# A change to a kernel

A Trainium2 kernel in raw Bass. Each change is traced through the code before it is run; then its result is given, and at the end why.

## The inputs

From the reference program:

~~~python
kernel_name = 'mk_recurrent_d1_jaxref_r8_9545c3'
~~~

The reference program's inputs, by name, type and shape:

~~~text
L0_attn_qkv: float32 [2, 1024, 256]
L0_attn_in_proj: float32 [768, 256]
L0_attn_in_proj_bias: float32 [768]
L0_attn_out_w: float32 [256, 256]
L0_attn_out_b: float32 [256]
L0_attn_alibi_slopes: float32 [16]
L0_ffn_w_norm: float32 [256]
L0_ffn_w_router: float32 [256, 32]
L0_ffn_w_gate: float32 [32, 256, 176]
L0_ffn_w_up: float32 [32, 256, 176]
L0_ffn_w_down: float32 [32, 176, 256]
L0_ffn_sw_gate: float32 [256, 704]
L0_ffn_sw_up: float32 [256, 704]
L0_ffn_sw_down: float32 [704, 256]
L0_ffn_w_shared_gate: float32 [256, 1]
~~~

## The kernel

This version passes the check below. Parts that the changes do not touch are left out, as marked.

~~~python
from contextlib import ExitStack
import concourse.bass as bass
from concourse import mybir
F32 = mybir.dt.float32
BF16 = mybir.dt.bfloat16
I32 = mybir.dt.int32
U32 = mybir.dt.uint32
ALU = mybir.AluOpType
ACT = mybir.ActivationFunctionType
AX_X = mybir.AxisListType.X
P = 128
B, S, D = 2, 1024, 256
T = B * S
NT = T // P
NQ = S // P
KC = D // P
H = 16
# ... lines 18 to 26 left out
LN_SLOPE = -0.6931471805599453 / (1 << 23)
LN_BASE = 0.6931471805599453 * (127 - 0.0430)
LN_EPS, RMS_EPS = 1e-5, 1e-6
UNITS = B * H
SLOTS = 4
SPLIT_ROWS = 6 * DH
SHIFT = SPLIT_ROWS
ROWS = SHIFT + 3 + 12
# ... lines 35 to 47 stand in the diff
    return s * (s + 1) // 2 * P
def build(nc, x, in_proj, in_b, out_w, out_b, slopes, w_norm, w_router, w_gate, w_up, w_down,
          sw_gate, sw_up, sw_down, w_sg, out):
    ctx = ExitStack()
    with ctx:
        def sb(name, shape, dt=F32):
            return ctx.enter_context(nc.sbuf_tensor(name, shape, dt))
        def sem(name):
            return ctx.enter_context(nc.semaphore(name))
# ... lines 57 to 60 left out
        slot_table = dram("slot_table", (CAP * E, 4), I32)
        q_parts = dram("q_parts", (3, B * D, S), BF16)
        k_parts = dram("k_parts", (3, B * D, S), BF16)
        q_alibi = dram("q_alibi", (UNITS, 15, S), BF16)
        k_alibi = dram("k_alibi", (UNITS, 15, S), BF16)
        att_rows = dram("att_rows", (B * D, S))
        XN = sb("XN", [P, NT, D])
        STACKS = sb("STACKS", [P, 2 * SLOTS, S], BF16)
# ... lines 69 to 74 left out
        VS = sb("VS", [P, UNITS, NQ * DH])
# ... lines 76 to 85 left out
        QS = [STACKS[:, r, :] for r in range(SLOTS)]
# ... lines 87 to 104 left out
        IDB = sb("IDB", [P, P], BF16)
# ... lines 106 to 141 left out
        DI = sb("DI", [P, TOPK, NT], I32)
        RWS = sb("RWS", [P, NT, TOPK, 4], I32)
        TI = sb("TI", [P, E, 4], I32)
        TABS = sb("TABS", [P, E * 4], I32)
        TS = sb("TS", [P, KC, NT])
        XS = sb("XS", [P, KC, B, NQ])
        XS2 = sb("XS2", [P, KC, B, NQ])
# ... lines 149 to 159 stand in the diff
        XET = sb("XET", [P, KC, P])
        IDX = sb("IDX", [P, SLOTS, 4], I32)
        RT = sb("RT", [P, BLK])
        HE = sb("HE", [FE, 2, CAP])
# ... lines 164 to 168 left out
        PSB = ctx.enter_context(nc.psum_tensor("PSB", [P, 8, 512], F32))
        psf = PSB[:, :, :].rearrange("p a n -> p (a n)")
# ... lines 171 to 207 left out
        stack_loaded = [sem(f"stack_loaded{r}") for r in range(SLOTS)]
        expert_loaded = [sem(f"expert_loaded{r}") for r in range(SLOTS)]
        p1_ready = sem("p1_ready")
        max_ready = sem("max_ready")
        exp1_done = sem("exp1_done")
        p2_ready = sem("p2_ready")
        exp2_done = sem("exp2_done")
# ... lines 215 to 219 left out
        seed_ready = sem("seed_ready")
        seed_exp = sem("seed_exp")
        c_chain = sem("c_chain")
        c_parts_ready = sem("c_parts_ready")
        c_rows_ready = sem("c_rows_ready")
        aux_ready = [sem(f"aux_ready{b}") for b in range(2)]
        shared_out = sem("shared_out")
        tanh_ready = sem("tanh_ready")
        silu_chain = sem("silu_chain")
        silu_done = sem("silu_done")
# ... lines 230 to 244 left out
        def bank(n):
            return PSB[:, n % 8, :]
        class Link:
            def __init__(self, eng, semaphore):
                self.eng, self.semaphore, self.n = eng, semaphore, 0
            def __call__(self, ins):
                self.n += 1
                ins.then_inc(self.semaphore, 1)
                self.eng.wait_ge(self.semaphore, self.n)
        def hold(eng, semaphore, count):
            eng.wait_ge(semaphore, count)
            eng.sem_inc(held, 1)
        def unit(it, k, per=1, add=0):
            return it * (SLOTS * per) + (per * k + add)
# ... lines 259 to 279 stand in the diff
                return ye_ready, unit(it, k, 1, 1)
            if task != GU and k % SLOTS == 3:
# ... lines 282 to 294 stand in the diff
            x_t = x.rearrange("b (t p) d -> p (b t) d", p=P)
            for g in range(4):
                sp.dma_start(XN[:, 4 * g:4 * g + 4, :], x_t[:, 4 * g:4 * g + 4, :]).then_inc(x_loaded[g], 16)
            sp.dma_start(INW, in_proj.rearrange("(a p) d -> p a d", p=P)).then_inc(w_loaded, 16)
# ... lines 299 to 318 left out
            for b in range(B):
                qa = q_alibi[b * H:(b + 1) * H, 3:15].rearrange("h (p r) s -> h p r s", r=4)
                ka = k_alibi[b * H:(b + 1) * H, 3:15].rearrange("h (p r) s -> h p r s", r=4)
                for dst, r, src in ((qa, 0, None), (qa, 2, None), (ka, 1, None), (ka, 3, None),
                                    (ka, 0, 0), (ka, 2, 1), (qa, 1, 2), (qa, 3, 3)):
                    source = SROW if src is None else \
# ... lines 325 to 348 left out
            def load_unit(u_head, u, slot):
                for dst, rows in ((QS, q_parts), (KS, k_parts)):
                    one = (rows[:, bass.ds(u_head, DH), :])
                    t = dst[slot]
                    if dst is QS:
# ... lines 354 to 356 left out
                    for r, part in plan:
                        sp.dma_start(t[r * DH:(r + 1) * DH, :], one[part]).then_inc(stack_loaded[slot], 16)
                sp.dma_start(QS[slot][SHIFT:ROWS, :], q_alibi[bass.ds(u, 1)].rearrange("a r s -> (a r) s"))\
                    .then_inc(stack_loaded[slot], 16)
                sp.dma_start(KS[slot][SHIFT:ROWS, :], k_alibi[bass.ds(u, 1)].rearrange("a r s -> (a r) s"))\
                    .then_inc(stack_loaded[slot], 16)
# ... lines 363 to 370 left out
            def phase(it, k):
                hold(sp, p2_ready, unit(it, k, NQ))
                bank_, before = aux(it, k - 1, DN)
                hold(sp, aux_ready[bank_], before + 1)
                load_unit(unit(it, k, DH, 3 * DH), unit(it, k, 1, 3), (k + 3) % SLOTS)
                store_heads(it, k - 1)
            def store_heads(it, k):
                hold(sp, o_evacuated, unit(it, k, 1, 1))
# ... lines 379 to 385 left out
            with sp.Fori(0, UNITS // SLOTS - 1) as it:
                for k in range(1, SLOTS + 1):
                    phase(it, k)
            for k in range(SLOTS):
                store_heads(UNITS // SLOTS - 1, k)
            for r in range(SLOTS):
                sp.wait_ge(o_stored[r], 64 * (UNITS // SLOTS + 1))
            sp.dma_start(ATTS, att_rows.rearrange("(b a p) t -> p b a t", b=B, p=P)).then_inc(fin_loaded, 16)
            sp.wait_ge(pv_done, UNITS * NQ)
            sp.dma_start(X, x_t).then_inc(fin_loaded, 16)
            sp.wait_ge(moe_added, 16 * UNITS)
# ... lines 397 to 403 left out
        def _(pe):
# ... lines 405 to 417 left out
            for base, src_t, ready in ((XN0, XN, xn_ready), (XF0, XF, xf_ready)):
                for g in range(8):
                    o = begin(base + g)
                    pe.wait_ge(ready, 2 * g + 2)
# ... lines 422 to 476 left out
                                  start=(a == 0), stop=False)
                    ins = pe.matmul(oo, BVR[:, DH * h:DH * h + 2 * DH], CNT[:, :, c:NQ - c:NQ - 1 - 2 * c],
                                    start=False, stop=True)
# ... lines 480 to 499 stand in the diff
                    c1 = min(c0 + 512, w)
                    pe.matmul(psf[:, base + c0:base + c1], q, KS[slot][0:ROWS, c0:c1],
# ... lines 502 to 514 stand in the diff
                key = KS[slot][0:ROWS, j * P:(j + 1) * P]
                for c0 in range(0, w, 512):
                    c1 = min(c0 + 512, w)
                    pe.matmul(psf[:, base + c0:base + c1], key, QS[slot][0:ROWS, j * P + c0:j * P + c1],
                              start=True, stop=(c0 > 0), skip_group_check=True)
                pe.matmul(psf[:, base:base + P], IDB[:, :], MK[:, :],
                          start=False, stop=True, skip_group_check=True).then_inc(p2_ready, 1)
            def values(it, k, s):
                j = step_tile(s)
                par = k % 2
# ... lines 525 to 528 left out
                probs = PB[:, par, prob_offset(s):prob_offset(s) + (s + 1) * P].rearrange("p (t q) -> p t q", q=P)
                for c in (3, 2, 1, 0):
# ... lines 531 to 533 left out
                    o = PSB[32 * c:32 * c + 32, O_BANK, 0:2 * P].rearrange("p (t q) -> p t q", q=P)
                    v = VH[:, par, j, :]
                    if c >= j:
                        ins = pe.matmul(o, v, probs[:, c - j:far - j + 1:far - c, :],
                                        start=False, stop=(j == 0), skip_group_check=True)
                    else:
                        ins = pe.matmul(o[:, 1, :], v, probs[:, far - j, :],
# ... lines 541 to 561 stand in the diff
                for c in range(KC):
                    ins = pe.transpose(o[:, c * P:(c + 1) * P], XE[:, k % 2, c * P:(c + 1) * P], IDF[:, :])
                ins.then_inc(ready, 1)
            def expert_up(it, k, o, ready):
                slot = k % SLOTS
                pe.wait_ge(expert_loaded[slot], turn(it, k, SLOTS, 48, 48))
# ... lines 568 to 574 left out
                ins.then_inc(ready, 1)
            def expert_down(it, k, o, ready):
                slot = k % SLOTS
                pe.wait_ge(silu_done, silu(it, k, GU) + 1)
                for f in range(2):
                    ins = pe.matmul(o[:, 0:D], HE[:, f, :], WD[slot][:, f, :], start=(f == 0), stop=(f == 1))
                ins.then_inc(ready, 1)
            def shared(it, k, task, part, last):
                slot, which = k % SLOTS, 0 if task == SA else 1
                b, _ = aux(it, k, aux_index(task, last))
                o, ready = PSB[:, AUX + b, :], aux_ready[b]
                if part == 0:
                    aux_begin(it, k, task, last)
                if slot < 3:
                    ch = 2 * slot + which
                    m = FSZ[ch]
                    if ch == 0 and part == 0:
                        pe.wait_ge(block_ready, turn(it, k, SLOTS, 1, 1))
# ... lines 593 to 596 left out
                else:
                    if which == 0 and part == 0:
                        pe.wait_ge(silu_done, silu(it, k, GU))
                    for ch in range(3 * part, 3 * part + 3):
                        m = FSZ[ch]
                        ins = pe.matmul(o[:, 0:D], HS[0:m, ch, which * P:(which + 1) * P], SWD[0:m, ch, :],
# ... lines 603 to 637 stand in the diff
            expert_down(UNITS // SLOTS - 1, SLOTS - 1, *aux_begin(UNITS // SLOTS - 1, SLOTS - 1, DN, True))
            pe.wait_ge(fin_loaded, 48)
            pe.wait_ge(o_evacuated, UNITS)
            pe.wait_ge(exp2_done, UNITS * NQ)
            for g in range(NT // 2):
                for a in range(2):
                    t = 2 * g + a
                    b, tb = t // NQ, t % NQ
                    for c in range(KC):
                        ins = pe.matmul(PSB[:, g, a * D:(a + 1) * D], ATTS[:, b, c, tb * P:(tb + 1) * P],
# ... lines 648 to 650 left out
        def _(act):
            def task(n):
# ... lines 653 to 658 left out
            for m in range(3):
                n = W0 + m
                evacuate(n, WIT[:, :, 2 * m * P:(2 * m + 2) * P].rearrange("p c (a m) -> p a c m", a=2),
                         task(n).rearrange("p (a c m) -> p a c m", a=2, c=KC))
            evacuate(W0 + 3, OWT[:, :, :].rearrange("p c (a m) -> p a c m", a=2),
                     task(W0 + 3).rearrange("p (a c m) -> p a c m", a=2, c=KC))
# ... lines 665 to 673 left out
            for base, dst in ((XN0, XNT), (XF0, XFT)):
                for g in range(8):
                    n = base + g
                    evacuate(n, dst[:, :, 2 * g * P:(2 * g + 2) * P].rearrange("p c (a m) -> p a c m", a=2),
                             task(n).rearrange("p (a c m) -> p a c m", a=2, c=KC))
            for g in range(2):
                n = R0 + g
                evacuate(n, LG[:, 8 * g:8 * g + 8, :],
                         task(n).rearrange("p (t e) -> p t e", e=64)[:, :, 0:E + 1])
            def qk(b):
                for j in range(8):
                    n, i, m = (QK0 if b == 0 else QK1) + j, 8 * b + j, j % 4
                    o = task(n)
# ... lines 687 to 691 left out
            act.activation(LE[:, :, :], LS0[:, :, :], ACT.Exp).then_inc(router_exp, 1)
            act.activation(W4E[:, :, :], W4[:, :, :], ACT.Exp).then_inc(router_exp, 1)
            act.activation(SGE[:, :], LG[:, :, E], ACT.Tanh, scale=0.5).then_inc(router_exp, 1)
            qk(0)
            qk(1)
            o = task(U0)
            act.activation(UL[:, :, :].rearrange("p (b h) s -> p h b s", b=B),
# ... lines 699 to 708 stand in the diff
                base = P2_BANK[s] * 512
                if s == 0 and k >= 1:
                    act.wait_ge(pv_done, unit(it, k, NQ, 1 - NQ))
# ... lines 712 to 721 stand in the diff
                return PSB[:, AUX + b, :]
            def tanh_gate(it, k, a, task_, rows):
                z = silu_index(k, task_)
                o = aux_task(it, k, a)
                if z >= 2:
                    act.wait_ge(silu_done, silu(it, k, task_) - 1)
                act.activation(ET[0:rows, z % 2, :], o[0:rows, 0:BLK], ACT.Tanh, scale=0.5)\
                    .then_inc(tanh_ready, 1)
            def shared(it, k, a, task_):
                which = 0 if task_ == SA else 1
# ... lines 732 to 734 left out
                else:
                    o = aux_task(it, k, a)
                    t = turn(it, k, SLOTS, 2, which)
# ... lines 738 to 747 stand in the diff
                if k >= 1:
                    act.wait_ge(ye_free, unit(it, k))
# ... lines 750 to 777 stand in the diff
                act.wait_ge(fin_z, g + 1)
                e = XFT[:, :, :].rearrange("p c n -> p (c n)")[:, 512 * g:512 * (g + 1)]
                act.activation(e, XN[:, 2 * g:2 * g + 2, :].rearrange("p a d -> p (a d)"), ACT.Tanh, scale=0.5).then_inc(fin_e, 1)
        @block.vector
        def _(dve):
            link = Link(dve, dve_self)
            def root(stats, n):
                dve.wait_ge(sqrt_ready, n)
                link(dve.reciprocal(stats[:, 2, :], stats[:, 1, :]))
                link(dve.tensor_tensor(stats[:, 3, :], stats[:, 2, :], stats[:, 2, :], ALU.mult))
                link(dve.tensor_tensor(stats[:, 4, :], stats[:, 3, :], stats[:, 0, :], ALU.mult))
                link(dve.tensor_scalar(stats[:, 3, :], stats[:, 4, :], -0.5, 1.5, ALU.mult, ALU.add))
                link(dve.tensor_tensor(stats[:, 5, :], stats[:, 3, :], stats[:, 2, :], ALU.mult))
# ... lines 791 to 803 left out
            dve.tensor_scalar(NRM[:, 0, :], MV[:, :, 1], LN_EPS, None, ALU.add).then_inc(stat_ready, 1)
# ... lines 805 to 807 left out
            link(dve.tensor_tensor(SLR[:, 0:1], SL[:, :], SLB[:, 0:1], ALU.subtract))
            link(dve.tensor_copy(SLB[:, 1:2], SLR[:, 0:1]))
            link(dve.tensor_tensor(SLR[:, 1:2], SLR[:, 0:1], SLB[:, 1:2], ALU.subtract))
            link(dve.tensor_copy(SLB[:, 2:3], SLR[:, 1:2]))
            link(dve.tensor_copy(SLP[:, :], SLB[:, :]))
            for p in range(3):
                ins = dve.tensor_scalar(SROW[:, p, :], ONER, SLP[:, p:p + 1], None, ALU.mult)
# ... lines 815 to 818 left out
            for t in range(NT):
                dve.tensor_scalar(XN[:, t, :], XN[:, t, :], MV[:, t, 0:1], NRM[:, 5, t:t + 1],
                                  ALU.subtract, ALU.mult).then_inc(xn_ready, 1)
            dve.wait_ge(row_loaded, 80)
            link(dve.tensor_scalar(BQS[:, 0:2], BQK[:, 0:2], SCALE, None, ALU.mult))
            link(dve.tensor_copy(BQS[:, 2:4], BQK[:, 2:4]))
            dve.wait_ge(ss_ready, NT)
            dve.tensor_scalar(NR2[:, 0, :], SS[:, :], 1.0 / D, RMS_EPS, ALU.mult, ALU.add).then_inc(stat_ready, 1)
# ... lines 827 to 829 left out
            for t in range(NT):
                dve.scalar_tensor_tensor(out=XF[:, t, :], in0=XN[:, t, :], scalar=NR2[:, 5, t:t + 1],
                                         in1=WN[:, :], op0=ALU.mult, op1=ALU.mult).then_inc(xf_ready, 1)
# ... lines 833 to 838 left out
            link(dve.tensor_tensor(LS0[:, :, :], LG[:, :, 0:E], V8[:, :, 0:1].broadcast_to([P, NT, E]), ALU.subtract))
            link(dve.tensor_tensor(W4[:, :, :], V8[:, :, 0:TOPK], V8[:, :, 0:1].broadcast_to([P, NT, TOPK]),
                                   ALU.subtract))
# ... lines 842 to 856 left out
            link(dve.tensor_tensor(PROD[:, :, 0:2, :], OH[:, :, 0:2, :], OH[:, :, 2:4, :], ALU.add))
            link(dve.tensor_tensor(MB[:, :, :], PROD[:, :, 0, :], PROD[:, :, 1, :], ALU.add))
            link(dve.memset(MC[:, 0, :], 0.0))
            for t in range(1, NT):
                ins = dve.tensor_tensor(MC[:, t, :], MC[:, t - 1, :], MB[:, t - 1, :], ALU.add)
# ... lines 862 to 864 left out
            def qk_split(b):
                for j in range(8):
# ... lines 867 to 872 left out
                    link(dve.tensor_tensor(QV[r], QV[r], SPL[r][:, 0, :], ALU.subtract))
                    link(dve.tensor_copy(SPL[r][:, 1, :], QV[r]))
                    dve.tensor_tensor(SPL[r][:, 2, :], QV[r], SPL[r][:, 1, :], ALU.subtract).then_inc(split_ready, 1)
            dve.wait_ge(router_exp, 3)
            link(dve.tensor_reduce(ZS[:, :], LE[:, :, :], AX_X, ALU.add))
            link(dve.reciprocal(ZR[:, :], ZS[:, :]))
            dve.wait_ge(token_ids, 3)
            link(dve.tensor_tensor(RWS[:, :, :, 1].bitcast(F32), W4E[:, :, :],
                                   ZR[:, :].unsqueeze(2).broadcast_to([P, NT, TOPK]), ALU.mult))
            link(dve.tensor_scalar(SG[:, :], SGE[:, :], 0.5, 0.5, ALU.mult, ALU.add))
            pos = bank(POS0).rearrange("p (t e) -> p t e", e=E)
            dve.wait_ge(pro_ready[POS0 % 8], POS0 // 8 + 1)
            dve.tensor_tensor(PROD, OH, pos.unsqueeze(2).broadcast_to([P, NT, TOPK, E]), ALU.mult)\
                .then_inc(pro_free[POS0 % 8], 1)
            dve.wait_ge(pro_free[POS0 % 8], POS0 // 8 + 1)
            link(dve.tensor_reduce(PK[:, :, :], PROD, AX_X, ALU.add))
            link(dve.tensor_scalar(BAD[:, :, :], PK[:, :, :], float(CAP), float(CAP * E), ALU.is_ge, ALU.mult))
            link(dve.scalar_tensor_tensor(out=DST[:, :, :], in0=PK[:, :, :], scalar=float(E), in1=IDXF[:, :, :],
                                          op0=ALU.mult, op1=ALU.add))
            link(dve.tensor_tensor(DST2[:, :, :], DST[:, :, :], BAD[:, :, :], ALU.add))
# ... lines 893 to 896 left out
            link(dve.tensor_reduce(TS[:, :, :], XNT[:, :, :].rearrange("p c (t q) -> p c t q", q=P), AX_X, ALU.add))
            ts = TS[:, :, :].rearrange("p c (b t) -> p c b t", b=B)
            link(dve.memset(XS[:, :, :, NQ - 1], 0.0))
            for t in reversed(range(NQ - 1)):
                link(dve.tensor_tensor(XS[:, :, :, t], XS[:, :, :, t + 1], ts[:, :, :, t + 1], ALU.add))
            dve.tensor_scalar(XS2[:, :, :, :], XS[:, :, :, :], FLOOR, None, ALU.mult).then_inc(tsum_ready, 1)
            qk_split(1)
            dve.wait_ge(alibi_stored, 16 * 10 * B)
            for g in range(8):
                n = V0 + g
                dve.wait_ge(pro_ready[n % 8], n // 8 + 1)
                for a in range(2):
                    t = 2 * g + a
                    b = t // NQ
                    ins = dve.tensor_tensor(VS[:, b * H:(b + 1) * H, DH * (t % NQ):DH * (t % NQ + 1)],
                                            bank(n)[:, a * D:(a + 1) * D].rearrange("p (h d) -> p h d", d=DH),
                                            BV[:, :].rearrange("p (h d) -> p h d", d=DH), ALU.add)
                    if a == 0:
# ... lines 915 to 942 stand in the diff
                dve.wait_ge(silu_chain, n + 1)
                dve.scalar_tensor_tensor(out=dst, in0=RT[0:rows, :], scalar=0.5, in1=psum[:, BLK:2 * BLK],
                                         op0=ALU.mult, op1=ALU.mult).then_inc(silu_done, 1)
            def shared(it, k, a, task_):
# ... lines 947 to 949 left out
                ch = 2 * slot + (0 if task_ == SA else 1)
                if ch == 0 and k >= SLOTS:
                    b, before = aux(it, k - 1, SB)
                    dve.wait_ge(aux_ready[b], before + 1)
                silu_up(it, k, a, task_, HS[0:FSZ[ch], ch, :], FSZ[ch])
            def evacuate_heads(it, k):
                slot = k % SLOTS
                dve.wait_ge(pv_done, unit(it, k, NQ, NQ))
                dve.wait_ge(o_stored[slot], turn(it, k, SLOTS, 64, 64))
                u = unit(it, k)
# ... lines 960 to 994 stand in the diff
            evacuate_heads(UNITS // SLOTS - 1, SLOTS - 1)
            dve.wait_ge(fin_loaded, 48)
            dve.wait_ge(ye_ready, UNITS)
# ... lines 998 to 1003 left out
            for g in range(NT // 2):
                c = slice(512 * g, 512 * (g + 1))
                dve.tensor_tensor(zf[:, c], zf[:, c], shf[:, c], ALU.add).then_inc(fin_z, 1)
            for g in range(NT // 2):
# ... lines 1008 to 1010 left out
                fin(dve.scalar_tensor_tensor(out=zf[:, c], in0=ef[:, c], scalar=1.0, in1=zf[:, c],
                                             op0=ALU.add, op1=ALU.mult))
                fin(dve.tensor_tensor(vf[:, 0:512].rearrange("p (a d) -> p a d", a=2),
                                      PSB[:, g, :].rearrange("p (a d) -> p a d", a=2),
                                      OB[:, :].unsqueeze(1).broadcast_to([P, 2, D]), ALU.add))
                fin(dve.scalar_tensor_tensor(out=vf[:, 512:1024], in0=vf[:, 0:512], scalar=0.5, in1=zf[:, c],
                                             op0=ALU.mult, op1=ALU.mult))
                dve.tensor_tensor(xall[:, c], xall[:, c], vf[:, 512:1024], ALU.add).then_inc(fin_out, 1)
                dve.wait_ge(fin_out, g + 1)
        @block.gpsimd
        def _(pool):
            link = Link(pool, pool_self)
            link(pool.memset(IDF[:, :], 0.0))
            link(pool.memset(IDB[:, :], 0.0))
# ... lines 1025 to 1031 left out
            pool.affine_select(out=IDB[:, :], in_=IDB[:, :], compare_op=ALU.not_equal, fill=1.0, base=0,
# ... lines 1033 to 1050 left out
            pool.tensor_scalar(CNT[:, :, :], CNT[:, :, :], FLOOR, None, ALU.mult).then_inc(const_ready, 1)
            pool.memset(VH[:, :, :, :], 0.0).then_inc(const_ready, 1)
            link(pool.memset(TI[:, :, :], 0))
            pool.iota(TI[:, :, 2], [[0, E]], base=T, channel_multiplier=1).then_inc(table_tile, 1)
            link(pool.memset(RWS[:, :, :, 3], 0))
# ... lines 1056 to 1095 stand in the diff
                for kk in range(TOPK):
                    pool.indirect_dma_start(
                        out=slot_table, out_offset=bass.IndirectOffsetOnAxis(ap=DI[:, kk, t:t + 1], axis=0),
                        in_=RWS[:, t, kk, :], in_offset=None, bounds_check=CAP * E - 1, oob_is_err=False)\
# ... lines 1100 to 1107 stand in the diff
            for n in range(V0, V0 + 8):
                pool.wait_ge(pro_free[n % 8], n // 8 + 1)
            def sbuf_cols(tile, start, n):
                return tile[:, start:start + n] if isinstance(start, int) else tile[:, bass.ds(start, n)]
            def prepare(it, k):
                slot, par = k % SLOTS, k % 2
                if k >= 2:
                    hold(pool, pv_done, unit(it, k, NQ, -NQ))
                vflat = VS[:, :, :].rearrange("p u n -> p (u n)")
                pool.tensor_copy(VH[:, par, :, 0:DH],
                                 sbuf_cols(vflat, unit(it, k, NQ * DH), NQ * DH)
                                 .rearrange("p (t d) -> p t d", d=DH)).then_inc(v_ready, 1)
                pool.tensor_copy(IDX[:, slot, :], sbuf_cols(TABS, unit(it, k, 4), 4)).then_inc(idx_ready, 1)
                hold(pool, idx_ready, unit(it, k, 1, 1))
                if k >= 2:
                    hold(pool, xet_ready, unit(it, k, 1, -1))
                pool.indirect_dma_start(
                    out=XE[:, par, :], out_offset=None, in_=xf_rows,
                    in_offset=bass.IndirectOffsetOnAxis(ap=IDX[:, slot, 0:1].bitcast(U32), axis=0),
                    bounds_check=T - 1, oob_is_err=False).then_inc(xe_loaded[par], 16)
            def copy_block(it, k):
                c0 = turn(it, k, SLOTS, BLK)
                src = XFT[:, :, c0:c0 + BLK] if isinstance(c0, int) else XFT[:, :, bass.ds(c0, BLK)]
                pool.tensor_copy(XFB[:, :, :], src).then_inc(block_ready, 1)
            def copy_scales(it, k):
                if k >= SLOTS:
                    hold(pool, *aux_done(it, k - 1, SB))
                pool.tensor_copy(SGB[:, :], sbuf_cols(SG, turn(it, k, SLOTS, 2), 2)).then_inc(scale_ready, 1)
            def scatter(it, k):
                slot, par = k % SLOTS, k % 2
                hold(pool, ye_ready, unit(it, k, 1, 1))
                if k >= 1:
                    hold(pool, moe_added, unit(it, k, 16))
                pool.sem_inc(ye_free, 1)
                pool.indirect_dma_start(
                    out=moe_rows, out_offset=bass.IndirectOffsetOnAxis(ap=IDX[:, slot, 2:3].bitcast(U32), axis=0),
                    in_=YE[:, par, :], in_offset=None, bounds_check=T + CAP - 1, oob_is_err=True,
                    compute_op=ALU.add).then_inc(moe_added, 16)
# ... lines 1146 to 1164 stand in the diff
        'L0_attn_alibi_slopes', 'L0_ffn_w_norm', 'L0_ffn_w_router', 'L0_ffn_w_gate', 'L0_ffn_w_up',
        'L0_ffn_w_down', 'L0_ffn_sw_gate', 'L0_ffn_sw_up', 'L0_ffn_sw_down', 'L0_ffn_w_shared_gate']
def kernel(**inputs):
    import numpy as _np
# ... lines 1169 to 1181 left out
~~~

## The check

Each version is built for the chip and then run in the instruction-level simulator with its race detector on. The run must end, and the outputs must be finite and agree with the reference within bounds. A version can fail by a data race, a semaphore race, a deadlock, NaN or inf, wrong values, a read of memory that it has not written, or a refusal by the build. The simulator fills memory that was never written with NaN and refuses most reads of bytes that still belong to an earlier tile. The race detector takes semaphore waits and drains, with what follows from them, as order. Queue order serves between TensorE's matmuls and transposes, except in the row-tile case below; on another engine it does not order a compute instruction's write after an earlier compute instruction's read, whatever the distance. It also counts as data races, when nothing orders them, two engines on one PSUM bank and 32-partition quadrant, reads included; two matmuls from different row tiles of one tiling mode into one bank and quadrant; and two Pool instructions in which different Q7 cores both read or both write the same 16 partitions, the cores being counted from each operand's start partition. A wait on an engine's compute instruction covers its earlier compute instructions. Most reads of SBUF or PSUM bytes last written under another tensor's name are refused, padding included.

## Change 1, to the kernel above

~~~diff
--- before.py
+++ after.py
@@ -35,13 +35,13 @@
 BLK = 256
 O_BANK, AUX = 5, 6
 PAD = 16
-TR, SA, CB, GU, SB, CA, DN = range(7)
-AUX_TASKS = 7
+TR, SA, C, GU, SB, DN = range(6)
+AUX_TASKS = 6
 W0, XN0, XF0, R0, QK0, POS0, QK1, V0, U0 = 0, 4, 12, 20, 22, 30, 31, 39, 47
 PRO_TASKS = 48
 def step_tile(s):
     return NQ - 1 - s
-AHEAD = NQ + NQ // 2
+AHEAD = 2 * NQ
 P1_BANK = [0, 2, 0, 2, 0, 1, 0, 2]
 P2_BANK = [4, 4, 4, 4, 3, 3, 3, 3]
 def prob_offset(s):
@@ -149,11 +149,11 @@
         UL = sb("UL", [P, UNITS, 2])
         NEGM = sb("NEGM", [P, 2, NQ])
         LSUM = sb("LSUM", [P, 2, NQ])
-        LNS = sb("LNS", [P, 2, 4])
-        LEX = sb("LEX", [P, 2, 4])
-        CC = sb("CC", [P, 2, 4])
-        CR = sb("CR", [P, 2, 2, 4])
-        C3 = sb("C3", [P, 2, 4, 3], BF16)
+        LNS = sb("LNS", [P, NQ])
+        LEX = sb("LEX", [P, NQ])
+        CC = sb("CC", [P, NQ])
+        CR = sb("CR", [P, 2, NQ])
+        C3 = sb("C3", [P, NQ, 3], BF16)
         VH = sb("VH", [P, 2, NQ, 2 * DH])
         OEV = sb("OEV", [P, SLOTS, 2, P])
         XE = sb("XE", [P, 2, D])
@@ -259,21 +259,17 @@
         def turn(it, k, n, per=1, add=0):
             return it * (SLOTS // n * per) + (per * (k // n) + add)
         def aux(it, k, a):
-            n = 2 + AUX_TASKS * k + a
+            n = 1 + AUX_TASKS * k + a
             return n % 2, it * (SLOTS * AUX_TASKS // 2) + n // 2
         def aux_index(task, last):
-            return task - (task > CB) - (task > CA) if last else task
+            return task - (task > C) if last else task
         def silu_index(k, task):
             return 10 * (k // SLOTS) + 3 * (k % SLOTS) + (0 if k % SLOTS == 3 else {SA: 0, GU: 1, SB: 2}[task])
         def silu(it, k, task):
             return it * 10 + silu_index(k, task)
-        def ahead_unit(n):
-            return (n + NQ // 2) // NQ - 2
         def aux_done(it, k, task):
-            if task == CB:
-                return c_rows_ready, unit(it, k, 2, 3)
-            if task == CA:
-                return c_rows_ready, unit(it, k, 2, 4)
+            if task == C:
+                return c_rows_ready, unit(it, k, 1, 2)
             if task == TR:
                 return xet_ready, unit(it, k, 1, 1)
             if task == DN:
@@ -282,13 +278,15 @@
                 return shared_out, turn(it, k, SLOTS, 2, 1 if task == SA else 2)
             return silu_done, silu(it, k, task) + 1
         def phases(eng, phase):
-            phase(0, 0, True, NQ)
-            phase(0, 1, False, NQ)
+            phase(0, 0, True, True)
+            phase(0, 1, False, True)
             with eng.Fori(0, UNITS // SLOTS - 1) as it:
                 for k in range(2, SLOTS + 2):
-                    phase(it, k, False, NQ)
-            phase(UNITS // SLOTS - 1, 2, False, NQ // 2)
-            phase(UNITS // SLOTS - 1, 3, False, 0)
+                    phase(it, k, False, True)
+            phase(UNITS // SLOTS - 1, 2, False, False)
+            phase(UNITS // SLOTS - 1, 3, False, False)
+        def is_last(it, k):
+            return isinstance(it, int) and unit(it, k) == UNITS - 1
         block = ctx.enter_context(nc.Block())
         @block.sync
         def _(sp):
@@ -480,20 +478,17 @@
             ins.then_inc(pro_ready[U0 % 8], 1)
             for b in range(8):
                 pe.wait_ge(pro_free[b], PRO_TASKS // 8)
-            def pass1(it, k, s, n=None):
+            def pass1(it, k, s):
                 i = step_tile(s)
-                du = 1 if s < NQ // 2 else 2
-                if n is not None:
-                    k = ahead_unit(n)
-                slot = (k + du) % SLOTS
+                slot = k % SLOTS
                 base = P1_BANK[s] * 512
-                if s == NQ // 2:
-                    pe.wait_ge(stack_loaded[slot], turn(it, k + 2, SLOTS, 14 * 16, 14 * 16))
+                if s == 0:
+                    pe.wait_ge(stack_loaded[slot], turn(it, k, SLOTS, 14 * 16, 14 * 16))
                 used = {0: -1, 1: 0, 2: 1, 3: 2, 4: 3, 5: 3, 6: 5, 7: 4}[s]
-                if n is None or unit(0, k, NQ, AHEAD + used) > 0:
-                    pe.wait_ge(exp1_done, unit(it, k, NQ, AHEAD + used))
-                if n is None and s == 1:
-                    pe.wait_ge(exp2_done, unit(it, k, NQ))
+                if k > 0 or used > 0:
+                    pe.wait_ge(exp1_done, unit(it, k, NQ, used))
+                if k >= 2 and s == 1:
+                    pe.wait_ge(exp2_done, unit(it, k, NQ, -2 * NQ))
                 w = P * (i + 1)
                 q = QS[slot][0:ROWS, i * P:(i + 1) * P]
                 for c0 in range(0, w, 512):
@@ -502,13 +497,13 @@
                               start=True, stop=(c1 < w), skip_group_check=True)
                 pe.matmul(psf[:, base + i * P:base + w], IDB[:, :], MQ[:, :],
                           start=False, stop=True, skip_group_check=True).then_inc(p1_ready, 1)
-            def pass2(it, k, s, last):
+            def pass2(it, k, s, ahead):
                 j = step_tile(s)
                 slot = k % SLOTS
                 base = P2_BANK[s] * 512
                 if s == 0:
-                    pe.wait_ge(c_rows_ready, unit(it, k, 2, 2))
-                if s == 4 and not last:
+                    pe.wait_ge(c_rows_ready, unit(it, k, 1, 1))
+                if s == 4 and ahead:
                     pe.wait_ge(exp1_done, unit(it, k, NQ, AHEAD + 4))
                 pe.wait_ge(exp2_done, unit(it, k, NQ, s))
                 w = P * (NQ - j)
@@ -541,21 +536,21 @@
                                         start=(far == j), stop=False, skip_group_check=True)
                 ins.then_inc(pv_done, 1)
             def aux_begin(it, k, task, last=False):
-                order = [t for t in range(AUX_TASKS) if not (last and t in (CB, CA))]
+                order = [t for t in range(AUX_TASKS) if not (last and t == C)]
                 a = order.index(task)
                 if a >= 2:
                     pe.wait_ge(*aux_done(it, k, order[a - 2]))
                 elif k >= 1:
-                    pe.wait_ge(*aux_done(it, k - 1, CA if a == 0 else DN))
-                else:
-                    pe.wait_ge(c_rows_ready, a + 1)
+                    pe.wait_ge(*aux_done(it, k - 1, SB if a == 0 else DN))
+                elif a == 1:
+                    pe.wait_ge(c_rows_ready, 1)
                 b, _ = aux(it, k, a)
                 return PSB[:, AUX + b, :], aux_ready[b]
-            def c_transpose(o, ready, half, parts_count):
+            def c_transpose(o, ready, parts_count):
                 pe.wait_ge(c_parts_ready, parts_count)
-                for i in range(4):
+                for i in range(NQ):
                     ins = pe.transpose(o[SHIFT:SHIFT + 3, i * P // 2:(i + 1) * P // 2].bitcast(BF16),
-                                       C3[:, half, i, :], IDB[:, :])
+                                       C3[:, i, :], IDB[:, :])
                 ins.then_inc(ready, 1)
             def expert_transpose(it, k, o, ready):
                 pe.wait_ge(xe_loaded[k % 2], turn(it, k, 2, 16, 16))
@@ -603,35 +598,33 @@
                                         start=(ch == 0), stop=(ch == NF - 1))
                 if part:
                     ins.then_inc(ready, 1)
-            for n in range(AHEAD):
-                pass1(0, None, (n + NQ // 2) % NQ, n)
-            for half in range(2):
-                c_transpose(PSB[:, AUX + half, :], aux_ready[half], half, half + 1)
+            for u in range(2):
+                for s in range(NQ):
+                    pass1(0, u, s)
+            c_transpose(PSB[:, AUX, :], aux_ready[0], 1)
             pe.wait_ge(sw_loaded, 64)
             def phase(it, k, first, ahead):
-                last = ahead == 0
+                last = is_last(it, k)
                 for s in range(NQ):
-                    if s < ahead:
-                        pass1(it, k, s)
-                    pass2(it, k, s, last)
+                    if ahead:
+                        pass1(it, k + 2, s)
+                    pass2(it, k, s, ahead)
                     if s >= 2:
                         values(it, k, s - 2)
                     elif not first:
                         values(it, k - 1, s + 6)
-                    if s == 0:
-                        if not first:
-                            expert_down(it, k - 1, *aux_begin(it, k - 1, DN))
+                    if s == 0 and not first:
+                        expert_down(it, k - 1, *aux_begin(it, k - 1, DN))
+                    if s == 1:
                         expert_transpose(it, k, *aux_begin(it, k, TR))
                     if s in (1, 2):
                         shared(it, k, SA, s - 1, last)
                     if s == 3 and not last:
-                        c_transpose(*aux_begin(it, k, CB), 0, unit(it, k, 2, 3))
+                        c_transpose(*aux_begin(it, k, C), unit(it, k, 1, 2))
                     if s == 4:
                         expert_up(it, k, *aux_begin(it, k, GU, last))
                     if s in (5, 6):
                         shared(it, k, SB, s - 5, last)
-                    if s == 6 and not last:
-                        c_transpose(*aux_begin(it, k, CA), 1, unit(it, k, 2, 4))
             phases(pe, phase)
             values(UNITS // SLOTS - 1, SLOTS - 1, 6)
             values(UNITS // SLOTS - 1, SLOTS - 1, 7)
@@ -699,10 +692,12 @@
                            o[:, 0:4 * H].rearrange("p (h b s) -> p h b s", h=H, b=B), ACT.Copy)\
                 .then_inc(pro_free[U0 % 8], 1)
             def exp1(it, k, s):
-                i, par = step_tile(s), (k + 1 + (s >= NQ // 2)) % 2
+                i, par = step_tile(s), k % 2
                 base = P1_BANK[s] * 512
                 sc = psf[:, base:base + (i + 1) * P]
-                act.wait_ge(max_ready, unit(it, k, NQ, AHEAD + s + 1))
+                act.wait_ge(max_ready, unit(it, k, NQ, s + 1))
+                if s == 0 and k >= 2:
+                    act.wait_ge(c_parts_ready, unit(it, k, 1, -1))
                 act.activation(sc, sc, ACT.Exp, bias=NEGM[:, par, i:i + 1],
                                accum_out=LSUM[:, par, i:i + 1]).then_inc(exp1_done, 1)
             def exp2(it, k, s):
@@ -712,10 +707,9 @@
                 act.wait_ge(p2_ready, unit(it, k, NQ, s + 1))
                 act.activation(PB[:, k % 2, prob_offset(s):prob_offset(s) + (s + 1) * P],
                                psf[:, base:base + (s + 1) * P], ACT.Exp).then_inc(exp2_done, 1)
-            def exp_seed(it, k, half):
-                n = unit(it, k, 2, half)
-                act.wait_ge(seed_ready, n + 1)
-                act.activation(LEX[:, half, :], LNS[:, half, :], ACT.Exp).then_inc(seed_exp, 1)
+            def exp_seed(it, k):
+                act.wait_ge(seed_ready, unit(it, k, 1, 1))
+                act.activation(LEX[:, :], LNS[:, :], ACT.Exp).then_inc(seed_exp, 1)
             def aux_task(it, k, a):
                 b, before = aux(it, k, a)
                 act.wait_ge(aux_ready[b], before + 1)
@@ -738,10 +732,11 @@
                     act.wait_ge(scale_ready, turn(it, k, SLOTS, 1, 1))
                     dst = SH[:, t, :] if isinstance(t, int) else SH[:, bass.ds(t, 1), :].rearrange("p o d -> p (o d)")
                     act.activation(dst, o[:, 0:D], ACT.Copy, scale=SGB[:, which:which + 1]).then_inc(shared_out, 1)
-            for n in range(AHEAD):
-                exp1(0, ahead_unit(n), (n + NQ // 2) % NQ)
-                if n in (5, 9):
-                    exp_seed(0, 0, n // 8)
+            for u in range(2):
+                for s in range(NQ):
+                    exp1(0, u, s)
+                    if u == 1 and s == 1:
+                        exp_seed(0, 0)
             def weigh(it, k, last):
                 o = aux_task(it, k, aux_index(DN, last))
                 act.wait_ge(idx_ready, unit(it, k, 1, 1))
@@ -750,28 +745,26 @@
                 act.activation(YE[:, k % 2, :], o[:, 0:D], ACT.Copy,
                                scale=IDX[:, k % SLOTS, 1:2].bitcast(F32)).then_inc(ye_ready, 1)
             def phase(it, k, first, ahead):
-                last = ahead == 0
+                last = is_last(it, k)
                 ix = lambda t: aux_index(t, last)
                 for s in range(NQ):
                     exp2(it, k, s)
                     if s == 0 and not first:
                         weigh(it, k - 1, False)
                     if s == 1:
+                        if not last:
+                            exp_seed(it, k + 1)
                         o = aux_task(it, k, ix(TR))
                         act.activation(XET[:, :, :].rearrange("p c m -> p (c m)"), o[:, 0:D], ACT.Copy)\
                             .then_inc(xet_ready, 1)
-                        if not last:
-                            exp_seed(it, k + 1, 0)
-                    if s == 4 and not last:
-                        exp_seed(it, k + 1, 1)
                     if s == 3:
                         shared(it, k, ix(SA), SA)
                     if s == 5:
                         tanh_gate(it, k, ix(GU), GU, FE)
                     if s == 7:
                         shared(it, k, ix(SB), SB)
-                    if s < ahead:
-                        exp1(it, k, s)
+                    if ahead:
+                        exp1(it, k + 2, s)
             phases(act, phase)
             weigh(UNITS // SLOTS - 1, SLOTS - 1, True)
             for g in range(NT // 2):
@@ -915,28 +908,28 @@
                         link(ins)
                 ins.then_inc(pro_free[n % 8], 1)
             def row_max(it, k, s):
-                i, par = step_tile(s), (k + 1 + (s >= NQ // 2)) % 2
+                i, par = step_tile(s), k % 2
                 base = P1_BANK[s] * 512
-                dve.wait_ge(p1_ready, unit(it, k, NQ, AHEAD + s + 1))
+                dve.wait_ge(p1_ready, unit(it, k, NQ, s + 1))
+                if s == 0 and k >= 2:
+                    dve.wait_ge(c_parts_ready, unit(it, k, 1, -1))
                 dve.tensor_reduce(NEGM[:, par, i:i + 1], psf[:, base:base + (i + 1) * P], AX_X, ALU.max,
                                   negate=True).then_inc(max_ready, 1)
             def clamp(it, k, s):
                 dve.wait_ge(exp2_done, unit(it, k, NQ, s + 1))
                 p = PB[:, k % 2, prob_offset(s):prob_offset(s) + (s + 1) * P]
                 dve.tensor_scalar(p, p, FLOOR, None, ALU.max).then_inc(clamp_done, 1)
-            def c_rows(semaphore, count, b, half, slot):
-                c0 = 512 * half
-                dve.wait_ge(semaphore, count)
-                dve.tensor_copy(QS[slot][SHIFT:SHIFT + 3, c0:c0 + 512],
-                                PSB[SHIFT:SHIFT + 3, AUX + b, 0:256].bitcast(BF16)).then_inc(c_rows_ready, 1)
-            def next_c_rows(it, k, task):
-                b, before = aux(it, k, task)
-                c_rows(aux_ready[b], before + 1, b, 0 if task == CB else 1, (k + 1) % SLOTS)
+            def c_rows(it, k, b, count):
+                dve.wait_ge(aux_ready[b], count)
+                dve.tensor_copy(QS[k % SLOTS][SHIFT:SHIFT + 3, :], PSB[SHIFT:SHIFT + 3, AUX + b, :].bitcast(BF16))\
+                    .then_inc(c_rows_ready, 1)
             def silu_up(it, k, a, task_, dst, rows):
                 b, _ = aux(it, k, a)
                 z = silu_index(k, task_)
                 n = silu(it, k, task_)
                 psum = PSB[0:rows, AUX + b, :]
+                if not (isinstance(n, int) and n == 0):
+                    dve.wait_ge(silu_done, n)
                 dve.wait_ge(tanh_ready, n + 1)
                 dve.scalar_tensor_tensor(out=RT[0:rows, :], in0=ET[0:rows, z % 2, :], scalar=1.0,
                                          in1=psum[:, 0:BLK], op0=ALU.add, op1=ALU.mult).then_inc(silu_chain, 1)
@@ -960,35 +953,34 @@
                 ul = UL[:, u, :] if isinstance(u, int) else UL[:, bass.ds(u, 1), :].rearrange("p o s -> p (o s)")
                 dve.tensor_tensor(OEV[:, slot, :, :], PSB[:, O_BANK, 0:2 * P].rearrange("p (t q) -> p t q", q=P),
                                   ul.unsqueeze(2).broadcast_to([P, 2, P]), ALU.add).then_inc(o_evacuated, 1)
-            for n in range(AHEAD):
-                row_max(0, ahead_unit(n), (n + NQ // 2) % NQ)
-            for half in range(2):
-                c_rows(aux_ready[half], 1, half, half, 0)
+            for u in range(2):
+                for s in range(NQ):
+                    row_max(0, u, s)
+            c_rows(0, 0, 0, 1)
             dve.wait_ge(pro_free[U0 % 8], U0 // 8 + 1)
             def phase(it, k, first, ahead):
-                last = ahead == 0
+                last = is_last(it, k)
                 ix = lambda t: aux_index(t, last)
                 for s in range(NQ):
                     if s > 0:
                         clamp(it, k, s - 1)
                     elif not first:
                         clamp(it, k - 1, NQ - 1)
-                    if s < ahead:
-                        row_max(it, k, s)
+                    if ahead:
+                        row_max(it, k + 2, s)
                     if s == 1 and not first:
                         evacuate_heads(it, k - 1)
                     if s == 3:
                         shared(it, k, ix(SA), SA)
                     if s == 4 and not last:
-                        next_c_rows(it, k, CB)
+                        b, before = aux(it, k, C)
+                        c_rows(it, k + 1, b, before + 1)
                     if s == 5:
                         if not first:
                             b, before = aux(it, k - 1, DN)
                             dve.wait_ge(aux_ready[b], before + 1)
                         silu_up(it, k, ix(GU), GU, HE[:, :, :].rearrange("p f c -> p (f c)"), FE)
                     if s == 7:
-                        if not last:
-                            next_c_rows(it, k, CA)
                         shared(it, k, ix(SB), SB)
             phases(dve, phase)
             clamp(UNITS // SLOTS - 1, SLOTS - 1, NQ - 1)
@@ -1056,40 +1048,40 @@
             pool.iota(RWS[:, :, :, 0], [[P, NT], [0, TOPK]], base=0, channel_multiplier=1).then_inc(token_ids, 1)
             pool.iota(RWS[:, :, :, 2], [[P, NT], [0, TOPK]], base=0, channel_multiplier=1).then_inc(token_ids, 1)
             pool.memset(RWS[:, :, :, 1], 0).then_inc(token_ids, 1)
-            def chain(it, k, half):
-                par, i0 = k % 2, 4 * half
-                n = unit(it, k, 2, half)
-                lsum, cc = LSUM[:, par, i0:i0 + 4], CC[:, half, :]
-                t, a = CR[:, half, 0, :], CR[:, half, 1, :]
-                hold(pool, exp1_done, unit(it, k, NQ, 4 * half + 4))
-                pool.tensor_scalar(LNS[:, half, :], lsum.bitcast(I32), LN_SLOPE, LN_BASE, ALU.mult, ALU.add)\
+            def chain(it, k):
+                par = k % 2
+                n = unit(it, k)
+                lsum, cc = LSUM[:, par, :], CC[:, :]
+                t, a = CR[:, 0, :], CR[:, 1, :]
+                hold(pool, exp1_done, unit(it, k, NQ, NQ))
+                pool.tensor_scalar(LNS[:, :], lsum.bitcast(I32), LN_SLOPE, LN_BASE, ALU.mult, ALU.add)\
                     .then_inc(seed_ready, 1)
                 hold(pool, seed_ready, n + 1)
                 if not (isinstance(it, int) and unit(it, k) == 0):
-                    hold(pool, c_rows_ready, n - 1)
-                pool.tensor_tensor(cc, NEGM[:, par, i0:i0 + 4], LNS[:, half, :], ALU.add).then_inc(c_chain, 1)
+                    hold(pool, c_rows_ready, n)
+                pool.tensor_tensor(cc, NEGM[:, par, :], LNS[:, :], ALU.add).then_inc(c_chain, 1)
                 hold(pool, seed_exp, n + 1)
-                pool.tensor_tensor(t, lsum, LEX[:, half, :], ALU.mult).then_inc(c_chain, 1)
-                hold(pool, c_chain, n * 11 + 2)
+                pool.tensor_tensor(t, lsum, LEX[:, :], ALU.mult).then_inc(c_chain, 1)
+                hold(pool, c_chain, unit(it, k, 11, 2))
                 pool.tensor_scalar(t, t, -1.0, None, ALU.add).then_inc(c_chain, 1)
-                hold(pool, c_chain, n * 11 + 3)
+                hold(pool, c_chain, unit(it, k, 11, 3))
                 pool.tensor_scalar(a, t, -1 / 3, 0.5, ALU.mult, ALU.add).then_inc(c_chain, 1)
-                hold(pool, c_chain, n * 11 + 4)
+                hold(pool, c_chain, unit(it, k, 11, 4))
                 pool.tensor_tensor(a, a, t, ALU.mult).then_inc(c_chain, 1)
-                hold(pool, c_chain, n * 11 + 5)
+                hold(pool, c_chain, unit(it, k, 11, 5))
                 pool.tensor_scalar(a, a, -1.0, None, ALU.add).then_inc(c_chain, 1)
-                hold(pool, c_chain, n * 11 + 6)
+                hold(pool, c_chain, unit(it, k, 11, 6))
                 pool.tensor_tensor(a, a, t, ALU.mult).then_inc(c_chain, 1)
-                hold(pool, c_chain, n * 11 + 7)
+                hold(pool, c_chain, unit(it, k, 11, 7))
                 pool.tensor_tensor(cc, cc, a, ALU.add).then_inc(c_chain, 1)
-                hold(pool, c_chain, n * 11 + 8)
-                pool.tensor_copy(C3[:, half, :, 0], cc).then_inc(c_chain, 1)
-                hold(pool, c_chain, n * 11 + 9)
-                pool.tensor_tensor(t, cc, C3[:, half, :, 0], ALU.subtract).then_inc(c_chain, 1)
-                hold(pool, c_chain, n * 11 + 10)
-                pool.tensor_copy(C3[:, half, :, 1], t).then_inc(c_chain, 1)
-                hold(pool, c_chain, n * 11 + 11)
-                pool.tensor_tensor(C3[:, half, :, 2], t, C3[:, half, :, 1], ALU.subtract).then_inc(c_parts_ready, 1)
+                hold(pool, c_chain, unit(it, k, 11, 8))
+                pool.tensor_copy(C3[:, :, 0], cc).then_inc(c_chain, 1)
+                hold(pool, c_chain, unit(it, k, 11, 9))
+                pool.tensor_tensor(t, cc, C3[:, :, 0], ALU.subtract).then_inc(c_chain, 1)
+                hold(pool, c_chain, unit(it, k, 11, 10))
+                pool.tensor_copy(C3[:, :, 1], t).then_inc(c_chain, 1)
+                hold(pool, c_chain, unit(it, k, 11, 11))
+                pool.tensor_tensor(C3[:, :, 2], t, C3[:, :, 1], ALU.subtract).then_inc(c_parts_ready, 1)
             pool.wait_ge(dest_ready, 1)
             pool.wait_ge(table_cleared, 16)
             for t in range(NT):
@@ -1100,8 +1092,7 @@
                         .then_inc(scattered, 16)
             pool.wait_ge(scattered, 16 * NT * TOPK)
             pool.dma_start(TABS[:, :], slot_table.rearrange("(c e) w -> c (e w)", e=E)).then_inc(table_loaded, 16)
-            chain(0, 0, 0)
-            chain(0, 0, 1)
+            chain(0, 0)
             pool.wait_ge(table_loaded, 16)
             pool.wait_ge(xf_stored, 16)
             pool.wait_ge(moe_started, 32)
@@ -1146,19 +1137,19 @@
             prepare(0, 0)
             copy_block(0, 0)
             def phase(it, k, first, ahead):
-                if ahead:
-                    chain(it, k + 1, 0)
-                    prepare(it, k + 1)
+                last = is_last(it, k)
+                if not last:
+                    chain(it, k + 1)
                 if not first:
                     scatter(it, k - 1)
+                if not last:
+                    prepare(it, k + 1)
                 if k % SLOTS == 0:
                     copy_scales(it, k)
-                if k % SLOTS == SLOTS - 1 and ahead:
+                if k % SLOTS == SLOTS - 1 and not last:
                     b, before = aux(it, k - 1, SB)
                     hold(pool, aux_ready[b], before + 1)
                     copy_block(it, k + 1)
-                if ahead:
-                    chain(it, k + 1, 1)
             phases(pool, phase)
             scatter(UNITS // SLOTS - 1, SLOTS - 1)
 _INS = ['L0_attn_qkv', 'L0_attn_in_proj', 'L0_attn_in_proj_bias', 'L0_attn_out_w', 'L0_attn_out_b',
~~~

### Trace

1. Hunks in order.
 - Constants: seven aux tasks become six (TR0 SA1 C2 GU3 SB4 DN5). AHEAD goes from 12 to 16.
 - Buffers: LNS, LEX, CC, CR and C3 lose their half axis and hold NQ=8 columns.
 - `aux`, `aux_index`, `aux_done`, `phases`: aux numbering starts at 1, c_rows_ready counts one per unit, and `is_last` is new.
 - PE: pass1 takes the unit itself. pass2's bank-3 wait depends on `ahead`. One c_transpose makes eight transposes, and TR moves to s=1.
 - ACT: exp1, exp_seed and the phase order.
 - DVE: row_max, c_rows, an extra silu_done wait, one c_rows call per phase.
 - Pool: one chain per unit; scatter now precedes prepare.

2. Trip counts. Phases 0 and 1, then `it` 0..6 with k=2..5 (phases 2..29), then 30 and 31. Pass1 covers units 0 and 1 in the prologue and phase+2 in phases 0..29, so the last is 31. exp1_done totals 256. chain, exp_seed and c_rows each run once in the prologue and in phases 0..30, so 32 times each. `is_last` is true only for it=7, k=3. The counts agree.

3. Aux numbering: n=1+6k+a, with n=0 the prologue transpose. Phase 0: TR n=1 (bank 7), SA 2 (bank 6), C 3 (7), GU 4 (6), SB 5 (7), DN 6 (6), next TR 7 (7). `n // 2` is the earlier count in that bank: DN(0) gives 3 after n=0,2,4. Four units add 24/2=12. In phase 31, C is dropped: TR n=187, SA 188, GU 189, SB 190, DN 191; PE, ACT and DVE all use a=0..4 there. PE order is DN(k-1) at s=0, TR then SA at s=1, C at 3, GU at 4, SB at 5 and 6, matching n.

4. Is an aux bank overwritten early? `aux_begin` waits for task n-2. TR waits for SB(k-1), SA for DN(k-1), C for TR, GU for SA, SB for C, DN for GU. At k=0, SA waits `c_rows_ready, 1`, the reader of n=0. TR at k=0 uses bank 7, freed by the pro_free waits. C done is `unit(it,k,1,2)`=k+2: the prologue gives 1 and phase k gives k+2. Closed.

5. Pass1 banks. Widths 1024, 896, 768, 640, 512, 384, 256, 128 occupy banks 0-1, 2-3, 0-1, 2-3, 0, 1, 0, 2. For unit u the exp1_done waits are 8u-1, 8u, 8u+1, 8u+2, 8u+3, 8u+3, 8u+5, 8u+4. Prior bank users are s=6 of u-1 (count 8u-1), s=7 of u-1 (8u), then s=0, 1, 2, 2, 4, 3 of u. Each is covered. row_max precedes exp1 through max_ready.

6. Does bank 3 collide with pass2? Pass2 s=4..7 uses banks 3-4. Pass1(k+2,1) waits `unit(it,k,NQ,-2*NQ)` with its own k, so 8·phase: every earlier phase's exp2. Pass2(k,4) waits 8(k+2)+4, which is exp1(k+2,3). For phase 2 these are 16 and 36. In phases 30 and 31 the latter wait is absent. There, pass2(30,4) waits exp2_done 244; exp2(30,3) follows exp1(31,7) on ACT, and a wait on an engine's compute instruction covers its earlier compute instructions. No conflict follows.

7. Stacks. SP phase k loads unit k+3 into slot (k-1)%4 after p2_ready 8k, when pass2(k-1) is finished. Pass1(k+3) starts in phase k+1, and its s=0 wait is 224·(turn+1); for unit 4 that is 448. Units 0..3 must come from the prologue, since the loop starts with unit 4; those load lines are left out.

8. Can c_rows spoil the rows that pass1 reads? c_rows(k+1) writes QS rows 96..98 in phase k after aux_ready for C. Pass1(k+1) was issued in phase k-1 or the prologue, earlier on PE than that transpose. For unit 0, both prologue pass1 sets precede c_transpose. Pass2(k+1,0) waits c_rows_ready k+2. Closed by PE completion order, which the Trainium skill (TensorE: Matmul & The Clock Gate) gives: matmuls complete in program order.

9. Shape of the wider transpose: eight outputs of 64 fp32 words, each 128 bf16, fill 512 words, exactly one 2 KiB bank. Each is unit step, even in length and starts on a 4-byte boundary, the form for which the skill's PSUM page says elements land at their own addresses. The DVE copy reads [3,1024] bf16 into QS [3,1024]. All columns are written, and C3[:, i, :] is [128,3]. Legal.

10. NEGM and LSUM, two parities. Row_max(u,0) and exp1(u,0) wait `c_parts_ready` u-1, so chain(u-2), which read that parity, is complete. Chain(u-2) itself held exp1_done 8(u-1), so exp1's NEGM reads are over too. For u=2 the value is 1; u=5 needs 4; u=31 needs 30.

11. Chain buffers. LNS is rewritten after the previous chain's seed_exp hold (ACT read) and c_chain hold (Pool read). LEX is rewritten after seed_ready, behind the multiply that read it. C3, CC and CR wait on `c_rows_ready, n`: chain(1) needs 1, chain(31) needs 31, supplied in phase 29. c_chain increments counted: cc, t, t, a, a, a, a, cc, C3, t, C3 = 11, and holds 2..11 match each producer.

12. Does the prologue deadlock? ACT stops after exp1(1,1) for seed_ready 1. Pool's chain(0) needs exp1_done 8, already given, and scatter waits fed by DVE work before row_max. Pool gets seed_exp 1, then c_parts 1; PE transposes; DVE copies. No cycle.

13. Does phase k deadlock? Pool chain(k+1) needs exp1_done 8(k+2), finished in ACT phase k-1, and exp_seed at ACT s=1. ACT s=0 has weigh(k-1), which needs DN(k-1) and ye_free k-1 from scatter(k-2), in Pool phase k-1. It does not need scatter(k-1), queued behind the chain. PE's C at s=3 waits c_parts k+2, then DVE s=4 releases SB at s=5. PE SA at s=1 needs weigh(k-1), reachable after exp2(k,0). PE TR needs the gather from prepare(k), in Pool phase k-1. Acyclic.

14. Pool reorder. Prepare(k+1) rewrites IDX[(k+1)%4], last used by unit k-3; scatter(k-1) already held moe_added 16(k-1), covering scatter(k-3). VH waits pv_done 8k, values(k-1,7), on PE at phase k s=1. XE waits xet_ready k. v_ready is needed only in phase k+1. copy_block(k+1) still holds the SB(k-1) aux count; for k=3, n=17 gives before=8.

15. RT on DVE: with fewer incidental orders, could one silu overwrite RT under the previous read? `dve.wait_ge(silu_done, n)` precedes the write. ET's reader n-2 is covered by ACT's `silu(...) - 1`. HE still waits DN(k-1). XET is rewritten after TR(k+1), behind GU(k) on PE.

16. Weighing. No fault remains. The riskiest access is row_max(k+2) overwriting NEGM while chains run, closed by `dve.wait_ge(c_parts_ready, unit(it, k, 1, -1))`; the next is bank 3, closed by the `AHEAD + 4` and `-2 * NQ` waits. The arithmetic per column is unchanged. Residual doubt lies in the omitted prologue stack loads. The forecast is a pass.

Verdict before the run: it passes the check (chance of passing: 88 in 100).

### Result

The version passed the check.

## Why change 1 passed

A near version failed with a data race:

~~~text
RaceCondition: Single-core race (core 0)
WRITE(RT) without proper synchronization with prior op READ(RT) which is DVE instruction #960, but this WRITE is only synchronized with DVE instructions through #959.
Prior Instruction I-4062 : DVE TensorScalarPtr wait:S[silu_chain]>=78 out=[dt.float32@HE_set:[[256, 88], [1, 256]]] in=[dt.float32@RT_set:[[256, 88], [1, 256]], 0.5, dt.float32@PSB_set+3328:[[4096, 88], [1, 256]]] op0=AluOpType.mult reverse0=False op1=AluOpType.mult reverse1=False apply_transpose=False is_tensor_scalar_addr=False is_scalar_tensor_tensor=True is_tensor_tensor_scan=False negate_second_output=False  update:S[silu_done]++1
[cut]
~~~

From that version to this one:

~~~diff
--- before.py
+++ after.py
@@ -929,4 +929,6 @@
                 n = silu(it, k, task_)
                 psum = PSB[0:rows, AUX + b, :]
+                if not (isinstance(n, int) and n == 0):
+                    dve.wait_ge(silu_done, n)
                 dve.wait_ge(tanh_ready, n + 1)
                 dve.scalar_tensor_tensor(out=RT[0:rows, :], in0=ET[0:rows, z % 2, :], scalar=1.0,
~~~

The weak place is RT, the single scratch buffer that each silu writes in its first DVE instruction and reads in its second. The near version's message names `WRITE(RT)` against a read with `wait:S[silu_chain]>=78`, output HE. So that read belongs to n=77, the GU task of phase 30. The overwriting instruction is not printed; likely it is n=78, the SB task of that phase. DVE was covered only through #959, likely the RT write of n=77, which that `silu_chain` wait covers.

In phases 0 to 29 a path exists without the new wait: after GU, DVE runs `row_max(it, k + 2, s)` at s=6. ACT waits for its max_ready in exp1, and only then issues the SB tanh that DVE awaits. Phase 30 has `ahead` False, so that path is gone. ACT's own wait, `silu(it, k, task_) - 1`, reaches only 77 for n=78, one short. PE's SB waits on C, not GU, as it waited on CB in the old kernel. The old kernel had CA, whose PE wait on GU reached DVE through `next_c_rows(it, k, CA)` just before SB.

`dve.wait_ge(silu_done, n)` now demands 78, so the n=77 read is complete. The rule, from the check and the message, is that DVE queue order does not order a write after an earlier read.

On a chip. No chip run of this version is shown, and a pass in the simulator leaves that open.

The trace in hindsight. The forecast was right. Step 15 decided it: it asked whether one silu could overwrite RT under the previous read and closed it with `dve.wait_ge(silu_done, n)`, the exact line the near version lacks. It spoke of "fewer incidental orders" without naming the removed CA task or phase 30, where the gap opens. Step 16 ranked NEGM and bank 3 as riskiest and did not return to RT. Step 7 rested on left-out prologue stack loads, and step 12 partly on unprinted DVE work before row_max; the pass settles both for the simulator. The deadlock arguments of steps 12 and 13 are also borne out there.

To carry over. When a task is removed from a shared ring, list the waits that went with it and check each single scratch buffer reused on one DVE queue, above all in the tail phases where look-ahead work no longer supplies an order.
